# A change to a kernel

A Trainium2 kernel in raw Bass. Each change is traced through the code before it is run; then its result is given, and at the end why.

## The inputs

From the reference program:

~~~python
kernel_name = 'mk_gnn_resnorm_d4_gnn_r32_f7b516'
~~~

The reference program's inputs, by name, type and shape:

~~~text
x: float32 [50000, 128]
src: int32 [50000]
dst: int32 [50000]
edge_attr_3: float32 [50000, 3]
edge_attr_64: float32 [50000, 64]
edge_weight: float32 [50000]
L0_gnn_pool_w: float32 [128, 128]
L0_gnn_pool_b: float32 [128]
L0_gnn_lin_w: float32 [128, 128]
L0_gnn_lin_b: float32 [128]
L0_gnn_bias: float32 [128]
L1_gnn_Ws: float32 [4, 128, 128]
L1_gnn_bs: float32 [4, 128]
L1_gnn_gammas: float32 [4, 128]
L1_gnn_betas: float32 [4, 128]
L1_gnn_lin1_w: float32 [128, 128]
L1_gnn_lin1_b: float32 [128]
L2_gnn_W_up0: float32 [32, 32]
L2_gnn_W_up1: float32 [32, 32]
L2_gnn_mlp_w0: float32 [8, 64]
L2_gnn_mlp_b0: float32 [64]
L2_gnn_mlp_w1: float32 [64, 64]
L2_gnn_mlp_b1: float32 [64]
L2_gnn_mlp_w2: float32 [64, 128]
L2_gnn_mlp_b2: float32 [128]
L2_gnn_W_out0: float32 [64, 32]
L2_gnn_W_out1: float32 [64, 32]
L3_gnn_W1: float32 [64, 128]
L3_gnn_b1: float32 [128]
L3_gnn_W2: float32 [128, 128]
L3_gnn_b2: float32 [128]
~~~

## The kernel

This version passes the check below. Parts that the changes do not touch are left out, as marked.

~~~python
from contextlib import ExitStack
import concourse.bass as bass
from concourse import mybir
P = 128
D = 128
N = 50000
TILES = 392
NP = TILES * P
TPC = 4
CW = TPC * P
C = TILES // TPC
ROWS = NP + 2 * P
EXT = D + 2
LANES = 2
# ... lines 15 to 20 left out
I32 = mybir.dt.int32
# ... lines 22 to 27 left out
        self.sem = ctx.enter_context(nc.semaphore(name))
        self.base = 0
    def at(self, count):
        return count + self.base
RING = 4
class Chunk:
    def __init__(self, turn, lap):
        self.turn, self.lap = turn, lap
        self.k = RING * turn + lap
        self.slot = lap % 2
        self.round = RING // 2 * turn + lap // 2
# ... lines 39 to 44 stand in the diff
def paced(eng, step):
    for lap in range(RING):
        step(Chunk(0, lap))
    with eng.Fori(1, TURNS) as i:
        for lap in range(RING):
            step(Chunk(i, lap))
    for c in TAIL:
        step(c)
def skewed(eng, early, late):
    early(Chunk(0, 0))
    for lap in range(1, RING):
        early(Chunk(0, lap))
        late(Chunk(0, lap - 1))
    with eng.Fori(1, TURNS) as i:
        for lap in range(RING):
# ... lines 60 to 65 left out
def early_chunk(k, ring=2):
    return isinstance(k, int) and k < ring
def rows_of(table, k, width=D):
    return table[bass.ds(k * CW, CW), 0:width].rearrange("(t p) d -> p t d", p=P)
def build(nc, a, out):
    with ExitStack() as ctx:
        def sb(name, shape, dt=F32):
            return ctx.enter_context(nc.sbuf_tensor(name, shape, dt))
# ... lines 74 to 99 left out
        pos_i = sb("pos_i", [P, TILES], I32)
# ... lines 101 to 105 left out
        ident = sb("ident", [P, P])
# ... lines 107 to 110 left out
        lane = sb("lane", [P, 1])
# ... lines 112 to 128 left out
        h2s = sb("h2s", [64, 2, CW])
# ... lines 130 to 132 left out
        gat = sb("gat", [P, RING, TPC, EXT])
        idx = sb("idx", [P, RING, TPC], I32)
        xin = sb("xin", [P, 2, CW])
        brd = sb("brd", [P, 2, CW])
        sca = sb("sca", [P, 2, CW])
        tmp = sb("tmp", [P, 2, CW])
        res = sb("res", [P, 2, TPC, EXT])
        dev = sb("dev", [P, 2, 2, CW])
        sml = sb("sml", [P, 2, 64])
        scn = sb("scn", [P, 2, CW])
        row1 = sb("row1", [1, 2, CW])
# ... lines 144 to 150 stand in the diff
        got = [signal(f"got{i}") for i in range(RING)]
        idx_ready = signal("idx_ready")
        ld = [signal(f"ld{i}") for i in range(2)]
        stored = [signal(f"stored{i}") for i in range(2)]
# ... lines 155 to 157 left out
        pe_t = signal("pe_t")
# ... lines 159 to 161 left out
        act_r = signal("act_r")
# ... lines 163 to 165 left out
        x_a = signal("x_a")
        x_b = signal("x_b")
        x_c = signal("x_c")
        x_d = signal("x_d")
        x_e = signal("x_e")
        x_f = signal("x_f")
        zeroed = signal("zeroed")
        act_e = signal("act_e")
        x_g = signal("x_g")
        x_h = signal("x_h")
        x_i = signal("x_i")
        x_j = signal("x_j")
        lanes = [signal(f"lane{i}") for i in range(LANES)]
        sort_load, sort_key, sort_got, sort_put, sort_tile, sort_step, sort_run, sort_sum, sort_move = (
            signal("sort_" + name) for name in ("load", "key", "got", "put", "tile", "step", "run", "sum", "move"))
        turn = {e: ctx.enter_context(nc.semaphore(f"turn_{e}")) for e in ("pool", "dve", "act", "pe", "sp")}
# ... lines 182 to 188 left out
        def hold(eng, name):
            eng.sem_inc(turn[name], 1)
        def first(k):
            return isinstance(k, int) and k == 0
        def pool_ready(pool, c, index, freed, per=1):
            if not early_chunk(c.k, RING):
                pool.wait_ge(freed.sem, freed.at(per * (c.k - RING + 1)))
                hold(pool, "pool")
            pool.tensor_copy(idx[:, c.lap, :], index[:, bass.ds(c.k * TPC, TPC)]).then_inc(idx_ready.sem, 1)
# ... lines 198 to 211 left out
        def wait_got(eng, c):
            eng.wait_ge(got[c.lap].sem, got[c.lap].at(16 * TPC * c.turn + 16 * TPC))
        def wait_loads(eng, slot, n, each):
            eng.wait_ge(ld[slot].sem, ld[slot].at(16 * each * n + 16 * each))
        def tiles(ap):
            return ap.rearrange("p (t d) -> p t d", t=TPC)
        with nc.Block() as block:
            @block.gpsimd
            def _(pool):
# ... lines 221 to 224 left out
                for m, op, step, mult in ((ident, ALU.not_equal, -1, 1), (below, ALU.is_ge, 1, -1),
                                          (above, ALU.is_ge, -1, 1)):
                    pool.affine_select(out=m[:], in_=m[:], compare_op=op, fill=1.0, base=0,
                                       pattern=[[step, P]], channel_multiplier=mult).then_inc(pool_link.sem, 1)
                pool.tensor_copy(lane[:], idx[:, 0, 0:1]).then_inc(pool_link.sem, 1)
# ... lines 230 to 297 left out
        with nc.Block() as block:
            @block.gpsimd
            def _(pool):
                pool.wait_ge(dve_link.sem, f_base)
                flag = pool.value_load(unsorted, min_val=0, max_val=1)
                with pool.If(flag > 0):
# ... lines 304 to 306 left out
                    with pool.Fori(0, TILES) as t:
                        pool.dma_start(keys, a["dst_row"][bass.ds(t * P + 1, P)].partition_broadcast(P))\
                            .then_inc(sort_load.sem, 16)
                        pool.tensor_copy(key_of, dst_i[:, bass.ds(t, 1)]).then_inc(sort_key.sem, 1)
# ... lines 311 to 504 left out
        pe_t.base = 3
# ... lines 506 to 557 left out
        hot = lrg[:, 0:4096].bitcast(BF16).rearrange("p (s t q v) -> p s t q v", s=2, t=TPC, q=4)
        iota_i = lrg[:, 4096:4352].bitcast(I32)
        iota_b = lrg[:, 4352:4480].bitcast(BF16)
        key_i = lrg[:, 4480:4480 + 4 * TILES].bitcast(I32).rearrange("p (q t) -> p q t", q=4)
        key_f = lrg[:, 6048:6048 + 4 * TILES].rearrange("p (q t) -> p q t", q=4)
# ... lines 563 to 565 left out
        with nc.Block() as block:
# ... lines 567 to 583 left out
            def _(pe):
                for b in (6, 7):
                    pe.matmul(ps[b][:], zer[0:1, 0:P], zer[0:1, :], start=True, stop=False, skip_group_check=True)
                def turn_rows(c):
# ... lines 588 to 594 left out
                    mm.then_inc(pe_t.sem, 1)
                def out_rows(c):
                    k, slot, n = c.k, c.slot, c.round
                    pe.wait_ge(dve_s.sem, dve_s.at(k + 1))
                    if not early_chunk(k):
                        pe.wait_ge(act_r.sem, act_r.at(k - 1))
# ... lines 601 to 607 left out
                def late(c):
# ... lines 609 to 615 left out
                    pe.wait_ge(x_i.sem, x_i.at(16 * k + 16))
# ... lines 617 to 624 left out
                    mm.then_inc(x_g.sem, 1)
# ... lines 626 to 634 left out
                pe.wait_ge(act_r.sem, act_r.at(C))
# ... lines 636 to 640 left out
            def _(act):
                def evacuate(c):
                    k, slot, n = c.k, c.slot, c.round
                    act.wait_ge(pe_t.sem, pe_t.at(k + 1))
# ... lines 645 to 647 left out
                    act.activation(xin[:, slot, :], ps[slot][:], ACT.Copy).then_inc(act_x.sem, 1)
# ... lines 649 to 656 left out
                def finish(c):
# ... lines 658 to 662 left out
                    act.activation(res[:, slot, :, 0:D], tiles(ps[4 + slot][:]), ACT.Copy).then_inc(act_r.sem, 1)
                    act.wait_ge(act_r.sem, act_r.at(k + 1))
                    hold(act, "act")
                    act.dma_start(rows_of(t_agg, k), res[:, slot, :, 0:D]).then_inc(stored[slot].sem, 16)
# ... lines 667 to 680 left out
                for s in range(2):
                    act.wait_ge(stored[s].sem, stored[s].at(8 * C))
            @block.vector
            def _(dve):
# ... lines 685 to 689 left out
                                                          ALU.arith_shift_right))
                link(dve, dve_link, dve.tensor_copy(key_f[:], key_i[:]))
                dve.wait_ge(pool_link.sem, i_base + 1)
# ... lines 693 to 698 stand in the diff
                        dve.wait_ge(dve_s.sem, dve_s.at(k))
                    hold(dve, "dve")
                    dve.tensor_tensor(tmp[:, 0, :], sca[:, slot, :], brd[:, slot, :], ALU.mult).then_inc(x_b.sem, 1)
                    dve.wait_ge(x_b.sem, x_b.at(k + 1))
                    dve.wait_ge(x_c.sem, x_c.at(k + 1))
                    if not early_chunk(k):
                        dve.wait_ge(pe_o.sem, pe_o.at(k - 1))
                    hold(dve, "dve")
# ... lines 707 to 719 stand in the diff
                link(dve, dve_link, dve.tensor_scalar(cs, ps[6][:], 1.0, None, ALU.max))
                link(dve, dve_link, dve.tensor_copy(cd, ps[7][:]))
                link(dve, dve_link, dve.memset(t5, 1.0))
                for h in range(2):
                    link(dve, dve_link, dve.tensor_tensor_scan(
                        ep[:, h * 256:(h + 1) * 256], t5[:, 0:256], cd[:, h * 256:(h + 1) * 256], 0.0,
                        ALU.mult, ALU.add))
                link(dve, x_h, dve.tensor_copy(sml[:, 0, 0:2], ep[:, 255:512:256]))
                dve.wait_ge(pe_s.sem, h_base + 1)
                link(dve, dve_link, dve.tensor_copy(sml[:, 0, 2:4], ps[3][:, 0:2]))
                for h in range(2):
                    link(dve, dve_link, dve.tensor_scalar(ep[:, h * 256:(h + 1) * 256], ep[:, h * 256:(h + 1) * 256],
                                                          sml[:, 0, 2 + h:3 + h], -float(NP), ALU.add, ALU.add))
# ... lines 733 to 752 left out
        chunkwise(x_i, per=16)
        chunkwise(pe_t, pe_o, x_a, x_b, x_c, act_x, act_q, act_r, dve_s)
        chunkwise(*ld, *stored, per=8)
        def node_pass(base_rows, agg, stores, extend=False, lanes_in=None):
# ... lines 757 to 760 left out
            with nc.Block() as block:
# ... lines 762 to 766 left out
                def _(sp):
                    def load(c):
# ... lines 769 to 772 left out
                        if lanes_in:
                            for l, table in enumerate(lanes_in):
                                sp.dma_start(tiles(wide[:, slot, l, :]), rows_of(table, k)).then_inc(ld[slot].sem, 16)
                        else:
                            sp.dma_start(tiles(brd[:, slot, :]), rows_of(base_rows, k)).then_inc(ld[slot].sem, 16)
                    paced(sp, load)
                @block.vector
                def _(dve):
                    def stats(c):
# ... lines 782 to 785 left out
                        if not early_chunk(k):
                            dve.wait_ge(act_r.sem, act_r.at(k - 1))
# ... lines 788 to 791 left out
                        else:
                            dve.tensor_tensor(tiles(sca[:, slot, :]), gat[:, c.lap, :, 0:D], tiles(brd[:, slot, :]),
                                              ALU.add).then_inc(x_a.sem, 1)
# ... lines 795 to 804 left out
                    def scales(c):
# ... lines 806 to 808 left out
                        dve.reciprocal(sml[:, slot, 36:40], sml[:, slot, 32:36]).then_inc(x_f.sem, 1)
# ... lines 810 to 816 left out
                def _(act):
# ... lines 818 to 823 left out
                    def normalise(c):
# ... lines 825 to 832 left out
                        for t in range(TPC):
                            op = act.activation(res[:, slot, t, 0:D], sca[:, slot, t * P:(t + 1) * P], ACT.Identity,
                                                bias=sml[:, slot, 40 + t:41 + t], scale=sml[:, slot, 36 + t:37 + t])
                        op.then_inc(act_r.sem, 1)
                        act.wait_ge(act_r.sem, act_r.at(k + 1))
# ... lines 838 to 842 left out
                    for s in range(2):
                        act.wait_ge(stored[s].sem, stored[s].at(8 * C * len(stores)))
# ... lines 845 to 851 left out
        def gcn_pass(l):
            table = t_x1e if l == 0 else t_h[l - 1]
            radial = l == 1
            loads = 1 if l == 0 else 3 if radial else 2
            acc = lrg[:, 0:2 * CW]
            saves = 2 if l == 0 or radial else 1
            freed = x_a if l == 0 else pe_t
            p_base = pe_o.base
            with nc.Block() as block:
# ... lines 861 to 867 left out
                def _(sp):
                    def load(c):
# ... lines 870 to 876 left out
                        sp.dma_start(sq9[:, slot, :], r_sq[:, bass.ds(k * CW, CW)]).then_inc(ld[slot].sem, 16)
                        if radial:
                            sp.dma_start(embs[:, slot, :], r_emb[:, bass.ds(k * CW, CW)]).then_inc(ld[slot].sem, 16)
                        if l:
                            sp.dma_start(brd[:, slot, :], r_ns.rearrange("t p -> (t p)")[bass.ds(k * CW, CW)]
                                         .partition_broadcast(P)).then_inc(ld[slot].sem, 16)
                    paced(sp, load)
                @block.tensor
                def _(pe):
                    def turn_rows(c):
# ... lines 887 to 896 stand in the diff
                        else:
                            wait_got(pe, c)
                        if not early_chunk(k):
                            pe.wait_ge(act_x.sem, act_x.at(k - 1))
                            if l == 0:
                                pe.wait_ge(x_d.sem, x_d.at(k - 1))
                        hold(pe, "pe")
                        if l == 0:
                            pe.matmul(ps[7][0:TPC, slot * P:(slot + 1) * P], sml[:, slot, 0:TPC], ident[:],
                                      start=True, stop=True)
                        for t in range(TPC):
                            rows_in = sca[:, slot, t * P:(t + 1) * P] if l == 0 else gat[:, c.lap, t, 0:D]
                            mm = pe.transpose(ps[slot][:, t * P:(t + 1) * P], rows_in, ident[:])
                        mm.then_inc(pe_t.sem, 1)
                    def late(c):
# ... lines 912 to 921 stand in the diff
                        if not early_chunk(k):
                            pe.wait_ge(act_r.sem, act_r.at(k - 1))
                        hold(pe, "pe")
                        for t in range(TPC):
                            pe.matmul(ps[4 + slot][:, t * P:(t + 1) * P], scn[:, slot, t * P:(t + 1) * P],
                                      gcn_w[:, l, :], start=True, stop=False)
                            mm = pe.matmul(ps[4 + slot][:, t * P:(t + 1) * P], sq9[:, slot, t * P:(t + 1) * P],
                                           bias9[:, l, :], start=False, stop=True)
# ... lines 930 to 935 stand in the diff
                                           ones[:, 0:1], start=(t == 0), stop=(t == TPC - 1))
                    mm.then_inc(x_f.sem, 1)
                @block.scalar
                def _(act):
                    def evacuate(c):
                        k, slot, n = c.k, c.slot, c.round
                        if radial:
                            act.wait_ge(x_d.sem, x_d.at(k + 1))
# ... lines 944 to 950 stand in the diff
                            act.wait_ge((dve_s if l == 0 else x_b).sem, (dve_s if l == 0 else x_b).at(k - 1))
                            if l == 0:
                                act.wait_ge(stored[slot].sem, stored[slot].at(16 * saves * n))
                        hold(act, "act")
                        if l == 0:
                            act.activation(nst[:, slot, :], ps[7][0:TPC, slot * P:(slot + 1) * P], ACT.Copy)\
                               .then_inc(x_d.sem, 1)
                            act.wait_ge(x_d.sem, x_d.at(k + 1))
                            hold(act, "act")
                            act.dma_start(r_ns[bass.ds(k * TPC, TPC), :], nst[:, slot, :]).then_inc(stored[slot].sem, 16)
                            act.activation(xin[:, slot, :], ps[slot][:], ACT.Copy).then_inc(act_x.sem, 1)
                        else:
                            act.activation(xin[:, slot, :], ps[slot][:], ACT.Relu, bias=aff[:, l - 1, 1:2],
                                           scale=aff[:, l - 1, 0:1]).then_inc(act_x.sem, 1)
                    def square(c):
                        k, slot, n = c.k, c.slot, c.round
                        act.wait_ge(x_g.sem, x_g.at(k + 1))
                        if not early_chunk(k):
                            act.wait_ge(pe_s.sem, pe_s.at(k - 1))
                        hold(act, "act")
# ... lines 971 to 976 stand in the diff
                        if not early_chunk(k):
                            act.wait_ge(stored[slot].sem, stored[slot].at(16 * saves * n))
                            act.wait_ge(dve_d.sem, dve_d.at(k - 1))
                        hold(act, "act")
                        for t in range(TPC):
                            op = act.activation(res[:, slot, t, 0:D], ps[4 + slot][:, t * P:(t + 1) * P], ACT.Relu,
                                                scale=ndst[:, bass.ds(k * TPC + t, 1)])
                        op.then_inc(act_r.sem, 1)
                        act.wait_ge(act_r.sem, act_r.at(k + 1))
# ... lines 986 to 995 stand in the diff
                    if l < LANES:
                        act.dma_start(t_acc[l][NP:ROWS, :].rearrange("(p r) d -> p (r d)", p=P), zer[:, 0:2 * D])\
                           .then_inc(loaded.sem, 16)
                    skewed(act, evacuate, late)
                    square(LAST)
                    if l < LANES:
                        act.wait_ge(loaded.sem, loaded.at(16))
                    for s in range(2):
                        act.wait_ge(stored[s].sem, stored[s].at(8 * saves * C))
                    act.wait_ge(x_e.sem, x_e.at(1))
                    act.activation(sml[:, 1, 4:5], sml[:, 1, 3:4], ACT.Sqrt, bias=epsc[:, 0:1])\
# ... lines 1007 to 1025 stand in the diff
                        if not early_chunk(k):
                            dve.wait_ge(pe_o.sem, pe_o.at(k - 1))
                        if not first(k):
                            dve.wait_ge(dve_s.sem, dve_s.at(k))
                        hold(dve, "dve")
                        if l:
                            dve.tensor_tensor(tmp[:, slot, :], xin[:, slot, :], brd[:, slot, :], ALU.mult)\
# ... lines 1033 to 1035 left out
                        dve.tensor_tensor_scan(scn[:, slot, :], mask[:, bass.ds(k * CW, CW)],
                                               (tmp if l else xin)[:, slot, :],
                                               0.0 if first(k) else scn[:, 1 - slot, CW - 1:CW],
                                               ALU.mult, ALU.add).then_inc(dve_s.sem, 1)
                    def deviate(c):
                        k, slot, n = c.k, c.slot, c.round
                        dve.wait_ge(act_r.sem, act_r.at(k + 1))
# ... lines 1043 to 1050 left out
                        dve.tensor_tensor(tiles(dev[:, slot, 0, :]), tiles(dev[:, slot, 0, :]),
                                          ends[:, bass.ds(k * TPC, TPC)].unsqueeze(2).to_broadcast([P, TPC, D]),
                                          ALU.mult).then_inc(x_g.sem, 1)
                        if not first(k):
                            gather_sums(c.before)
                    def gather_sums(c):
                        k, slot = c.k, c.slot
                        dve.wait_ge(act_q.sem, act_q.at(k + 1))
                        if first(k):
                            dve.wait_ge(x_h.sem, x_h.at(1))
                        else:
                            dve.wait_ge(pe_s.sem, pe_s.at(k))
                        hold(dve, "dve")
# ... lines 1064 to 1069 stand in the diff
                    m = sml[:, 1, :]
                    link(dve, dve_link, dve.tensor_scalar(m[:, 0:2], ps[6][:, 0:2], 1.0 / N, None, ALU.mult))
                    link(dve, dve_link, dve.tensor_tensor(m[:, 2:3], m[:, 0:1], m[:, 0:1], ALU.mult))
# ... lines 1073 to 1075 left out
                    link(dve, dve_link, dve.tensor_tensor(aff[:, l, 0:1], m[:, 5:6], w["gamT"][:, l:l + 1], ALU.mult))
                    link(dve, dve_link, dve.tensor_scalar(m[:, 6:7], w["bsT"][:, l:l + 1], 0.0, m[:, 0:1],
                                                          ALU.max, ALU.add))
                    link(dve, dve_link, dve.tensor_tensor(m[:, 7:8], m[:, 6:7], aff[:, l, 0:1], ALU.mult))
# ... lines 1080 to 1101 left out
        with nc.Block() as block:
            @block.sync
            def _(sp):
                def load(c):
                    k, slot, n = c.k, c.slot, c.round
                    if not early_chunk(k):
                        sp.wait_ge(pe_t.sem, pe_t.at(L1 * (k - 1)))
# ... lines 1109 to 1113 left out
            def _(pe):
                def turn_rows(c):
                    k, slot, n = c.k, c.slot, c.round
                    wait_loads(pe, slot, n, L1)
                    for l in range(L1):
# ... lines 1119 to 1123 left out
                        mm.then_inc(pe_t.sem, 1)
                def late(c):
                    k, slot, n = c.k, c.slot, c.round
                    pe.wait_ge(dve_s.sem, dve_s.at(k + 1))
                    if not early_chunk(k):
                        pe.wait_ge(act_r.sem, act_r.at(k - 1))
# ... lines 1130 to 1138 left out
            def _(act):
                def normed(c):
                    k, slot, n = c.k, c.slot, c.round
                    for l in range(L1):
                        act.wait_ge(pe_t.sem, pe_t.at(L1 * k + l + 1))
                        if l == 0 and not early_chunk(k):
                            act.wait_ge(x_a.sem, x_a.at(2 * (k - 1)))
                        hold(act, "act")
                        act.activation(hfm[:, slot, l, :], ps[l][:], ACT.Relu, bias=aff[:, l, 1:2],
                                       scale=aff[:, l, 0:1]).then_inc(act_x.sem, 1)
                def finish(c):
# ... lines 1150 to 1154 left out
                    act.activation(res[:, slot, :, 0:D], tiles(ps[4 + slot][:]), ACT.Relu).then_inc(act_r.sem, 1)
                    act.wait_ge(act_r.sem, act_r.at(k + 1))
                    hold(act, "act")
                    act.dma_start(rows_of(t_agg, k), res[:, slot, :, 0:D]).then_inc(stored[slot].sem, 16)
                skewed(act, normed, finish)
                for s in range(2):
                    act.wait_ge(stored[s].sem, stored[s].at(8 * C))
# ... lines 1162 to 1182 left out
        chunkwise(x_a, per=2)
# ... lines 1184 to 1191 left out
        with nc.Block() as block:
# ... lines 1193 to 1196 left out
            def _(sp):
                def load(c):
# ... lines 1199 to 1204 left out
                    sp.dma_start(h2s[:, slot, :], r_h2[:, bass.ds(k * CW, CW)]).then_inc(ld[slot].sem, 16)
                    for c in range(4):
                        sp.dma_start(brd[32 * c:32 * c + 32, slot, :],
                                     r_y[c, bass.ds(k * CW, CW)].partition_broadcast(32)).then_inc(ld[slot].sem, 16)
                paced(sp, load)
            @block.tensor
            def _(pe):
                def early(c):
# ... lines 1213 to 1219 left out
                    mm.then_inc(pe_t.sem, 1)
                def out_rows(c):
                    k, slot, n = c.k, c.slot, c.round
                    pe.wait_ge(dve_s.sem, dve_s.at(2 * k + 2))
                    if not first(k):
                        pe.wait_ge(act_r.sem, act_r.at(k))
# ... lines 1226 to 1232 left out
                def late(c):
                    k, slot, n = c.k, c.slot, c.round
                    pe.wait_ge(act_x.sem, act_x.at(k + 1))
                    if not first(k):
                        pe.wait_ge(x_d.sem, x_d.at(k))
# ... lines 1238 to 1245 left out
                    pe.matmul(ps[4][:], w["mlp_w2A"][:], h2s[:, slot, :], start=True, stop=True).then_inc(pe_s.sem, 1)
                    pe.matmul(ps[6][:], w["w_ss"][:], xin[:, slot, :], start=True, stop=True).then_inc(x_a.sem, 1)
                    pe.matmul(ps[5][:], w["mlp_w2B"][:], h2s[:, slot, :], start=True, stop=True).then_inc(pe_s.sem, 1)
                    pe.wait_ge(x_b.sem, x_b.at(k + 1))
                    hold(pe, "pe")
                    pe.matmul(ps[7][:], w["w_dot"][:], vy, start=False, stop=True,
                              skip_group_check=True).then_inc(zeroed.sem, 1)
# ... lines 1253 to 1257 left out
            def _(act):
                def early(c):
                    k, slot, n = c.k, c.slot, c.round
                    act.wait_ge(pe_t.sem, pe_t.at(k + 1))
# ... lines 1262 to 1264 left out
                    act.activation(xin[:, slot, :], ps[slot][:], ACT.Copy).then_inc(act_x.sem, 1)
                def finish(c):
# ... lines 1267 to 1271 left out
                    act.activation(res[:, slot, :, 0:D], tiles(ps[3][:]), ACT.Copy,
                                   scale=1.0 / (32.0 ** 0.5 * 8.0 * 16.0)).then_inc(act_r.sem, 1)
                    act.wait_ge(act_r.sem, act_r.at(k + 1))
                    hold(act, "act")
                    act.dma_start(rows_of(t_agg, k), res[:, slot, :, 0:D]).then_inc(stored[slot].sem, 16)
                def late(c):
# ... lines 1278 to 1282 left out
                    act.activation(wA, ps[4][:], ACT.Identity, bias=w["mlp_b2A"][:, 0:1]).then_inc(dve_d.sem, 1)
                    act.wait_ge(pe_s.sem, pe_s.at(2 * k + 2))
                    if not first(k):
                        act.wait_ge(x_d.sem, x_d.at(k))
                    hold(act, "act")
                    act.activation(wB, ps[5][:], ACT.Identity, bias=w["mlp_b2B"][:, 0:1]).then_inc(dve_d.sem, 1)
# ... lines 1289 to 1292 left out
                for s in range(2):
                    act.wait_ge(stored[s].sem, stored[s].at(8 * C))
            @block.vector
            def _(dve):
                def step(c):
# ... lines 1298 to 1300 left out
                    if not first(k):
                        dve.wait_ge(zeroed.sem, zeroed.at(k))
                    hold(dve, "dve")
                    dve.tensor_tensor(vy, ps[7][:], brd[:, slot, :], ALU.mult).then_inc(x_b.sem, 1)
# ... lines 1305 to 1309 left out
                    dve.tensor_tensor(mA, ps[6][:], wA, ALU.mult).then_inc(act_e.sem, 1)
                    dve.wait_ge(act_e.sem, act_e.at(k + 1))
                    hold(dve, "dve")
                    dve.tensor_tensor(mA, mA, brd[:, slot, :], ALU.mult).then_inc(x_c.sem, 1)
# ... lines 1314 to 1318 left out
                    dve.tensor_tensor_scan(sA[slot], here, mA, 0.0 if first(k) else sA[1 - slot][:, CW - 1:CW],
                                           ALU.mult, ALU.add).then_inc(dve_s.sem, 1)
                    dve.wait_ge(zeroed.sem, zeroed.at(k + 1))
                    dve.wait_ge(dve_d.sem, dve_d.at(2 * k + 2))
                    hold(dve, "dve")
                    dve.tensor_tensor(mB, ps[7][:], wB, ALU.mult).then_inc(x_d.sem, 1)
                    dve.wait_ge(x_d.sem, x_d.at(k + 1))
                    hold(dve, "dve")
                    dve.tensor_tensor_scan(sB[slot], here, mB, 0.0 if first(k) else sB[1 - slot][:, CW - 1:CW],
                                           ALU.mult, ALU.add).then_inc(dve_s.sem, 1)
                paced(dve, step)
        gathered()
        chunkwise(pe_t, pe_o, x_b, x_c, x_d, act_x, act_r, act_e, zeroed)
        chunkwise(x_a, pe_s, dve_d, dve_s, per=2)
# ... lines 1333 to 1347 stand in the diff
            @block.gpsimd
            def _(pool):
                def scatter(c):
                    k, slot = c.k, c.slot
                    pool.wait_ge(act_r.sem, act_r.at(k + 1))
                    pool.wait_ge(x_d.sem, x_d.at(k + 1))
# ... lines 1354 to 1356 left out
                def scatter_tile(c, t):
                    lane, lap = t % LANES, t // LANES
                    if not (first(c.k) and lap == 0):
# ... lines 1360 to 1367 stand in the diff
                    pool_ready(pool, c, dst_i, x_b)
                    pool.wait_ge(act_r.sem, act_r.at(b.k + 1))
                    pool.wait_ge(x_d.sem, x_d.at(b.k + 1))
# ... lines 1371 to 1374 left out
                for lap in range(2):
                    pool_gather(pool, Chunk(0, lap), t_x3, dst_i, D, x_b)
                for lap in range(2, RING):
                    ahead(Chunk(0, lap))
                with pool.Fori(1, TURNS) as i:
                    for lap in range(RING):
                        ahead(Chunk(i, lap))
# ... lines 1382 to 1385 left out
                for lane in range(LANES):
                    pool.wait_ge(lanes[lane].sem, lanes[lane].at(16 * TPC // LANES * C))
            @block.sync
            def _(sp):
                def load(c):
                    k, slot, n = c.k, c.slot, c.round
                    if not early_chunk(k):
                        sp.wait_ge(pe_t.sem, pe_t.at(k - 1))
# ... lines 1394 to 1396 left out
                    sp.dma_start(att[:, slot, :], a["edge_attr"][:, bass.ds(k * CW, CW)]).then_inc(ld[slot].sem, 16)
# ... lines 1398 to 1401 left out
            def _(pe):
                def filt1(c):
# ... lines 1404 to 1408 left out
                    pe.matmul(ps[slot][:], w["W1"][:], att[:, slot, :], start=True, stop=True).then_inc(pe_t.sem, 1)
                def dedupe(c):
# ... lines 1411 to 1413 left out
                    if not early_chunk(k):
                        pe.wait_ge(act_r.sem, act_r.at(k - 1))
# ... lines 1416 to 1420 left out
                def late(c):
                    k, slot, n = c.k, c.slot, c.round
                    pe.wait_ge(x_e.sem, x_e.at(k + 1))
                    if not early_chunk(k):
                        pe.wait_ge(x_i.sem, x_i.at(k - 1))
# ... lines 1426 to 1432 left out
                    if not first(k):
                        dedupe(c.before)
                skewed(pe, filt1, late)
                dedupe(LAST)
            @block.scalar
            def _(act):
                def soft1(c):
                    k, slot, n = c.k, c.slot, c.round
                    act.wait_ge(x_g.sem, x_g.at(k + 1))
# ... lines 1442 to 1444 left out
                    hold(act, "act")
                    act.activation(f1[slot], f1[slot], ACT.Ln, bias=half[:, 0:1], scale=0.5).then_inc(act_x.sem, 1)
# ... lines 1447 to 1457 stand in the diff
                        summed(c.before)
                    act.wait_ge(x_h.sem, x_h.at(k + 1))
# ... lines 1460 to 1463 left out
                    act.activation(f2[slot], f2[slot], ACT.Ln, bias=half[:, 0:1], scale=0.5).then_inc(x_f.sem, 1)
                act.preload_act_table_set("natural_log_exp_and_others")
                skewed(act, soft1, late)
                summed(LAST)
            @block.vector
            def _(dve):
                link(dve, dve_link, dve.tensor_copy(src_f, esrc_i[:]))
                link(dve, dve_link, dve.tensor_scalar(away, src_f, -1.0, lane[:, 0:1], ALU.mult, ALU.add))
                link(dve, dve_link, dve.tensor_scalar(sml[:, 0, 63:64], w["b1"][:], -LOG2, None, ALU.add))
                def early(c):
                    k, slot, n = c.k, c.slot, c.round
                    dve.wait_ge(pe_t.sem, pe_t.at(k + 1))
# ... lines 1476 to 1478 left out
                    dve.tensor_scalar(f1[slot], ps[slot][:], w["b1"][:, 0:1], 40.0, ALU.add, ALU.min)\
                       .then_inc(x_g.sem, 1)
# ... lines 1481 to 1483 left out
                    if not first(k):
                        dve.wait_ge(x_d.sem, x_d.at(k))
                    hold(dve, "dve")
                    dve.tensor_tensor(tiles(eqs[slot]), tiles(srow[slot]),
                                      esrc_i[:, bass.ds(k * TPC, TPC)].unsqueeze(2).to_broadcast([P, TPC, P]),
                                      ALU.is_equal).then_inc(x_a.sem, 1)
                    dve.wait_ge(x_a.sem, x_a.at(k + 1))
                    hold(dve, "dve")
                    dve.tensor_tensor(tiles(eqb), tiles(eqs[slot]), below[:].unsqueeze(1).to_broadcast([P, TPC, P]),
                                      ALU.mult).then_inc(x_c.sem, 1)
                    dve.wait_ge(x_c.sem, x_c.at(4 * k + 1))
                    hold(dve, "dve")
                    dve.tensor_reduce(sml[:, slot, 0:TPC], tiles(eqb), AX, ALU.max).then_inc(x_c.sem, 1)
                    dve.wait_ge(x_c.sem, x_c.at(4 * k + 2))
                    hold(dve, "dve")
                    dve.tensor_tensor(sml[:, slot, 8:8 + TPC], sml[:, slot, 0:TPC], away[:, bass.ds(k * TPC, TPC)],
                                      ALU.mult).then_inc(x_c.sem, 1)
                    dve.wait_ge(x_c.sem, x_c.at(4 * k + 3))
                    hold(dve, "dve")
# ... lines 1503 to 1513 stand in the diff
                                             op0=ALU.add, op1=ALU.max).then_inc(x_e.sem, 1)
                def late(c):
# ... lines 1516 to 1520 left out
                def message(c):
# ... lines 1522 to 1526 left out
                    dve.scalar_tensor_tensor(out=msg[slot], in0=ps[2 + slot][:], scalar=-LOG2, in1=f2[slot],
                                             op0=ALU.add, op1=ALU.max).then_inc(x_i.sem, 1)
                    dve.wait_ge(x_i.sem, x_i.at(k + 1))
# ... lines 1530 to 1605 left out
~~~

## The check

Each version is built for the chip and then run in the instruction-level simulator with its race detector on. The run must end, and the outputs must be finite and agree with the reference within bounds. A version can fail by a data race, a semaphore race, a deadlock, NaN or inf, wrong values, a read of memory that it has not written, or a refusal by the build. The simulator fills memory that was never written with NaN and refuses most reads of bytes that still belong to an earlier tile.

## Change 1, to the kernel above

~~~diff
--- before.py
+++ after.py
@@ -39,6 +39,9 @@
     @property
     def before(self):
         return Chunk(self.turn, self.lap - 1) if self.lap else Chunk(self.turn - 1, RING - 1)
+    @property
+    def after(self):
+        return Chunk(self.turn, self.lap + 1) if self.lap < RING - 1 else Chunk(self.turn + 1, 0)
 TURNS = C // RING
 TAIL = [Chunk(TURNS, lap) for lap in range(C % RING)]
 LAST = TAIL[-1]
@@ -144,7 +147,7 @@
         nst = sb("nst", [TPC, 2, P])
         embs = sb("embs", [8, 2, CW])
         att = sb("att", [64, 2, CW])
-        sidx = sb("sidx", [P, 2, TPC], I32)
+        sidx = sb("sidx", [P, RING, TPC], I32)
         lrg = sb("lrg", [P, 5 * 2048])
         ps = [ctx.enter_context(nc.psum_tensor(f"ps{i}", [P, CW], F32)) for i in range(8)]
         loaded = signal("loaded")
@@ -693,6 +696,13 @@
                 link(dve, dve_link, dve.tensor_copy(iota_b, iota_i))
                 def scan(c):
                     k, slot, n = c.k, c.slot, c.round
+                    if not early_chunk(k):
+                        dve.wait_ge(x_g.sem, x_g.at(k - 1))
+                        hold(dve, "dve")
+                    for t in range(TPC):
+                        for q in range(4):
+                            dve.tensor_scalar(hot[:, slot, t, q, :], iota_b, key_f[:, q, bass.ds(k * TPC + t, 1)],
+                                              None, ALU.is_equal).then_inc(x_i.sem, 1)
                     wait_loads(dve, slot, n, 1)
                     dve.wait_ge(act_q.sem, act_q.at(k + 1))
                     if not first(k):
@@ -707,13 +717,6 @@
                     dve.tensor_tensor_scan(scn[:, slot, :], neg[slot], tmp[:, 0, :],
                                            0.0 if first(k) else scn[:, 1 - slot, CW - 1:CW],
                                            ALU.add, ALU.max).then_inc(dve_s.sem, 1)
-                    if not early_chunk(k):
-                        dve.wait_ge(x_g.sem, x_g.at(k - 1))
-                        hold(dve, "dve")
-                    for t in range(TPC):
-                        for q in range(4):
-                            dve.tensor_scalar(hot[:, slot, t, q, :], iota_b, key_f[:, q, bass.ds(k * TPC + t, 1)],
-                                              None, ALU.is_equal).then_inc(x_i.sem, 1)
                 paced(dve, scan)
                 dve.wait_ge(x_g.sem, x_g.at(C))
                 cs, cd, ep, z, t5 = (work[:, i, :] for i in range(5))
@@ -887,10 +890,10 @@
                         k, slot, n = c.k, c.slot, c.round
                         if radial:
                             wait_loads(pe, slot, n, loads)
-                            if not first(k):
-                                pe.wait_ge(x_i.sem, x_i.at(k))
+                            if not early_chunk(k):
+                                pe.wait_ge(x_i.sem, x_i.at(k - 1))
                             hold(pe, "pe")
-                            pe.matmul(ps[2][0:64, :], w["mlp_w0"][:], embs[:, slot, :], start=True, stop=True)\
+                            pe.matmul(ps[2 + slot][0:64, :], w["mlp_w0"][:], embs[:, slot, :], start=True, stop=True)\
                               .then_inc(x_d.sem, 1)
                         if l == 0:
                             pe.wait_ge(x_a.sem, x_a.at(3 * k + 3))
@@ -912,10 +915,10 @@
                         k, slot, n = c.k, c.slot, c.round
                         if radial:
                             pe.wait_ge(x_i.sem, x_i.at(k + 1))
-                            if not first(k):
-                                pe.wait_ge(x_j.sem, x_j.at(k))
+                            if not early_chunk(k):
+                                pe.wait_ge(x_j.sem, x_j.at(k - 1))
                             hold(pe, "pe")
-                            pe.matmul(ps[3][0:64, :], w["mlp_w1"][:], sca[0:64, slot, :], start=True, stop=True)\
+                            pe.matmul(ps[6 + slot][0:64, :], w["mlp_w1"][:], sca[0:64, slot, :], start=True, stop=True)\
                               .then_inc(zeroed.sem, 1)
                         pe.wait_ge(dve_s.sem, dve_s.at(k + 1))
                         wait_loads(pe, slot, n, loads)
@@ -930,6 +933,8 @@
                         mm.then_inc(pe_o.sem, 1)
                     skewed(pe, turn_rows, late)
                     pe.wait_ge(pe_s.sem, pe_s.at(C))
+                    if radial:
+                        pe.wait_ge(x_j.sem, x_j.at(C))
                     for q in range(2):
                         for t in range(TPC):
                             mm = pe.matmul(ps[6][:, q:q + 1], acc[:, q * CW + t * P:q * CW + (t + 1) * P],
@@ -944,7 +949,7 @@
                             if not early_chunk(k):
                                 act.wait_ge(zeroed.sem, zeroed.at(k - 1))
                             hold(act, "act")
-                            act.activation(sca[0:64, slot, :], ps[2][0:64, :], ACT.Silu, bias=w["mlp_b0"][:, 0:1])\
+                            act.activation(sca[0:64, slot, :], ps[2 + slot][0:64, :], ACT.Silu, bias=w["mlp_b0"][:, 0:1])\
                                .then_inc(x_i.sem, 1)
                         act.wait_ge(pe_t.sem, pe_t.at(k + 1))
                         if not early_chunk(k):
@@ -971,6 +976,13 @@
                         act.activation(dev[:, slot, 1, :], dev[:, slot, 0, :], ACT.Square).then_inc(act_q.sem, 1)
                     def late(c):
                         k, slot, n = c.k, c.slot, c.round
+                        if radial:
+                            act.wait_ge(zeroed.sem, zeroed.at(k + 1))
+                            if not early_chunk(k):
+                                act.wait_ge(stored[slot].sem, stored[slot].at(16 * saves * n))
+                            hold(act, "act")
+                            act.activation(h2s[:, slot, :], ps[6 + slot][0:64, :], ACT.Silu, bias=w["mlp_b1"][:, 0:1])\
+                               .then_inc(x_j.sem, 1)
                         if not first(k):
                             square(c.before)
                         act.wait_ge(pe_o.sem, pe_o.at(k + 1))
@@ -986,10 +998,6 @@
                         hold(act, "act")
                         act.dma_start(rows_of(t_h[l], k), res[:, slot, :, 0:D]).then_inc(stored[slot].sem, 16)
                         if radial:
-                            act.wait_ge(zeroed.sem, zeroed.at(k + 1))
-                            hold(act, "act")
-                            act.activation(h2s[:, slot, :], ps[3][0:64, :], ACT.Silu, bias=w["mlp_b1"][:, 0:1])\
-                               .then_inc(x_j.sem, 1)
                             act.wait_ge(x_j.sem, x_j.at(k + 1))
                             hold(act, "act")
                             act.dma_start(r_h2[:, bass.ds(k * CW, CW)], h2s[:, slot, :]).then_inc(stored[slot].sem, 16)
@@ -1007,19 +1015,22 @@
                        .then_inc(act_link.sem, 1)
                 @block.vector
                 def _(dve):
+                    def normed(c):
+                        k, slot, n = c.k, c.slot, c.round
+                        wait_got(dve, c)
+                        if not early_chunk(k):
+                            dve.wait_ge(pe_t.sem, pe_t.at(k - 1))
+                        hold(dve, "dve")
+                        dve.tensor_copy(sml[:, slot, 0:TPC], gat[:, c.lap, :, D]).then_inc(x_a.sem, 1)
+                        dve.tensor_tensor(tiles(sca[:, slot, :]), gat[:, c.lap, :, 0:D],
+                                          gat[:, c.lap, :, D:D + 1].to_broadcast([P, TPC, D]), ALU.mult)\
+                           .then_inc(x_a.sem, 1)
+                        dve.tensor_copy(pos_i[:, bass.ds(k * TPC, TPC)], gat[:, c.lap, :, D + 1])\
+                           .then_inc(x_a.sem, 1)
                     def scan(c):
                         k, slot, n = c.k, c.slot, c.round
-                        if l == 0:
-                            wait_got(dve, c)
-                            if not early_chunk(k):
-                                dve.wait_ge(pe_t.sem, pe_t.at(k - 1))
-                            hold(dve, "dve")
-                            dve.tensor_copy(sml[:, slot, 0:TPC], gat[:, c.lap, :, D]).then_inc(x_a.sem, 1)
-                            dve.tensor_tensor(tiles(sca[:, slot, :]), gat[:, c.lap, :, 0:D],
-                                              gat[:, c.lap, :, D:D + 1].to_broadcast([P, TPC, D]), ALU.mult)\
-                               .then_inc(x_a.sem, 1)
-                            dve.tensor_copy(pos_i[:, bass.ds(k * TPC, TPC)], gat[:, c.lap, :, D + 1])\
-                               .then_inc(x_a.sem, 1)
+                        if l == 0 and c is not LAST:
+                            normed(c.after)
                         dve.wait_ge(act_x.sem, act_x.at(k + 1))
                         if l:
                             wait_loads(dve, slot, n, loads)
@@ -1064,6 +1075,8 @@
                         dve.tensor_tensor(acc, acc, dev[:, slot, :, :].rearrange("p q v -> p (q v)"), ALU.add)\
                            .then_inc(pe_s.sem, 1)
                     dve.memset(acc, 0.0).then_inc(x_h.sem, 1)
+                    if l == 0:
+                        normed(Chunk(0, 0))
                     skewed(dve, scan, deviate)
                     gather_sums(LAST)
                     dve.wait_ge(x_f.sem, x_f.at(1))
@@ -1333,15 +1346,13 @@
         chunkwise(*ld, per=8 * 5)
         chunkwise(*stored, per=8)
         node_pass(t_x2, t_agg, [t_x3, t_acc[0], t_acc[1]])
-        eq = lrg[:, 0:512].rearrange("p (t v) -> p t v", t=TPC)
         eqs = [lrg[:, 1024 * s:1024 * s + CW] for s in range(2)]
         eqb = lrg[:, 512:1024]
         f1 = [lrg[:, 2048 + CW * s:2048 + CW * (s + 1)] for s in range(2)]
         f2 = [lrg[:, 3072 + CW * s:3072 + CW * (s + 1)] for s in range(2)]
         msg = [lrg[:, 4096 + CW * s:4096 + CW * (s + 1)] for s in range(2)]
         srow = [lrg[:, 5120 + CW * s:5120 + CW * (s + 1)].bitcast(I32) for s in range(2)]
-        ab = lrg[:, 6144:6144 + CW]
-        ex = lrg[:, 6656:6656 + CW]
+        summed_rows = dev[:].rearrange("p a b (t d) -> p (a b) t d", d=D)
         src_f = lrg[:, 8192:8192 + TILES]
         away = lrg[:, 8704:8704 + TILES]
         with nc.Block() as block:
@@ -1360,8 +1371,8 @@
                         pool.wait_ge(lanes[lane].sem, lanes[lane].at(16 * (TPC // LANES * c.k + lap)))
                         hold(pool, "pool")
                     pool.indirect_dma_start(t_acc[lane],
-                                            bass.IndirectOffsetOnAxis(ap=sidx[:, c.slot, t:t + 1], axis=0),
-                                            res[:, c.slot, t, 0:D], None, compute_op=ALU.add)\
+                                            bass.IndirectOffsetOnAxis(ap=sidx[:, c.lap, t:t + 1], axis=0),
+                                            summed_rows[:, c.lap, t, :], None, compute_op=ALU.add)\
                         .then_inc(lanes[lane].sem, 16)
                 def ahead(c):
                     b = c.before.before
@@ -1447,11 +1458,11 @@
                 def summed(c):
                     k, slot, n = c.k, c.slot, c.round
                     act.wait_ge(pe_o.sem, pe_o.at(k + 1))
-                    if not early_chunk(k):
+                    if not early_chunk(k, RING):
                         for lane in range(LANES):
-                            act.wait_ge(lanes[lane].sem, lanes[lane].at(16 * TPC // LANES * (k - 1)))
+                            act.wait_ge(lanes[lane].sem, lanes[lane].at(16 * TPC // LANES * (k - RING + 2)))
                     hold(act, "act")
-                    act.activation(res[:, slot, :, 0:D], tiles(ps[4 + slot][:]), ACT.Copy).then_inc(act_r.sem, 1)
+                    act.activation(summed_rows[:, c.lap, :, :], tiles(ps[4 + slot][:]), ACT.Copy).then_inc(act_r.sem, 1)
                 def late(c):
                     k, slot, n = c.k, c.slot, c.round
                     if not first(k):
@@ -1503,11 +1514,11 @@
                     dve.tensor_tensor(sml[:, slot, 16:16 + TPC], sml[:, slot, 8:8 + TPC],
                                       src_f[:, bass.ds(k * TPC, TPC)], ALU.add).then_inc(x_c.sem, 1)
                     dve.wait_ge(x_c.sem, x_c.at(4 * k + 4))
-                    if not early_chunk(k):
+                    if not early_chunk(k, RING):
                         for lane in range(LANES):
-                            dve.wait_ge(lanes[lane].sem, lanes[lane].at(16 * TPC // LANES * (k - 1)))
-                    hold(dve, "dve")
-                    dve.tensor_copy(sidx[:, slot, :], sml[:, slot, 16:16 + TPC]).then_inc(x_d.sem, 1)
+                            dve.wait_ge(lanes[lane].sem, lanes[lane].at(16 * TPC // LANES * (k - RING + 1)))
+                    hold(dve, "dve")
+                    dve.tensor_copy(sidx[:, c.lap, :], sml[:, slot, 16:16 + TPC]).then_inc(x_d.sem, 1)
                     dve.wait_ge(act_x.sem, act_x.at(k + 1))
                     hold(dve, "dve")
                     dve.scalar_tensor_tensor(out=f1[slot], in0=ps[slot][:], scalar=sml[:, 0, 63:64], in1=f1[slot],
~~~

### Trace

1. Hunks in order.
- `Chunk.after` is added.
- `sidx` grows to RING laps.
- In the first scan pass the `hot` compares move ahead of `wait_loads`.
- Radial `turn_rows`: `ps[2]` becomes `ps[2 + slot]`, and the wait becomes `x_i.at(k - 1)`.
- Radial `late`: `ps[3]` becomes `ps[6 + slot]`, and the wait becomes `x_j.at(k - 1)`.
- PE tail: `x_j.at(C)` is added before `ps[6]` sums.
- ACT reads `ps[2 + slot]`; the `h2s` activation moves to the head of `late`.
- DVE, l == 0: `normed` is split out and run one chunk ahead through `c.after`.
- Last scatter pass: `eq`, `ab`, `ex` go; `summed_rows` over `dev` replaces `res`; the lanes waits become RING deep.

2. `after`. C = 98, TURNS = 24, TAIL = chunks 96 and 97. `Chunk(0, 3).after` is Chunk(1, 0), k = 4; at i = 23, lap 3, it gives Chunk(24, 0), k = 96; chunk 96 gives 97. `c is not LAST` is an identity test; it stops chunk 97 if the unprinted tail of `skewed` walks the TAIL objects as `paced` does. Each chunk then gets `normed` once.

3. `hot` moved. Can scan(k) now block itself? It waits `x_g.at(k - 1)`, that is PE `late(k - 2)`, before producing `dve_s` number k + 1. `late(k - 2)` is partly left out; the printed `out_rows` asks `dve_s.at(k + 1)` of its own chunk, which for k - 2 is k - 1, already made by scan(k - 2). PE still waits `x_i.at(16 * k + 16)`, and there are still 16 increments per chunk. No cycle shows. `iota_b` is written through `link` just before the first compare; the body of `link` is left out.

4. Radial banks. Chunk 2 writes `ps[2]` after `x_i.at(1)`, the ACT read of chunk 0. Chunk 3 writes `ps[3]` after `x_i.at(2)`. `ps[6 + slot]` at chunk k waits `x_j.at(k - 1)`, so chunk k - 2 was read. Transposes use banks 0 and 1, outputs 4 and 5. The final `ps[6]` sums come after `x_j.at(C)`. Each double buffer is a whole bank (512 fp32), so overlap between slots is harmless.

5. `h2s`. Radial has saves = 2, so 32 per chunk on `stored[slot]`. Chunk 2, n = 1, waits 32: both stores of chunk 0. Chunk 97, n = 48, waits 1536, which is 48 chunks. The store still follows `x_j.at(k + 1)`.
Can ACT `late(k)` deadlock on `zeroed.at(k + 1)`? PE `late(k)` needs `x_i.at(k + 1)` from ACT `evacuate(k)` and `x_j.at(k - 1)` from ACT `late(k - 2)`, both earlier on ACT. PE `late(k - 1)` before it needs `dve_s.at(k)`, from scan(k - 1), and `act_r.at(k - 2)`. All of these are earlier, so it proceeds.

6. `normed` buffers. normed(k + 1) overwrites `sca` and `sml` of slot (k + 1) % 2 after `pe_t.at(k)`, so the transposes and small matmul of chunk k - 1 are done; PE matmuls complete in order. `x_a` stays at three per chunk, and PE waits `x_a.at(3 * k + 3)`. SBUF is sound.

7. What went away when `normed` left its place? Formerly normed(k) stood in scan(k), behind scan(k - 1) with its `dve.wait_ge(act_x.sem, act_x.at(k + 1))`, in value `act_x.at(k)` for chunk k - 1. So PE `turn_rows(k)`, which waits `x_a.at(3 * k + 3)`, ran after ACT had finished evacuating chunk k - 1. Now normed(k) runs at the head of scan(k - 1), before that wait.
Which PSUM accesses depended on it? PE writes `ps[7][0:TPC, slot * P:(slot + 1) * P]`, and ACT reads the same expression into `nst`. Both slots lie in one tensor [P, 512] fp32, which is one 2 KiB bank, at partitions 0 to 3, one quadrant.

8. First trips at l == 0. DVE: normed(0) brings x_a to 3; scan(0) then runs normed(1), which waits only for `got[1]`, bringing x_a to 6. PE: `turn_rows(0)` writes `ps[7][0:4, 0:128]`, transposes to `ps[0]`, pe_t = 1. ACT `evacuate(0)` waits `pe_t.at(1)`, then reads `ps[7][0:4, 0:128]`. PE `turn_rows(1)` waits x_a 6; chunk 1 is early, so neither the `act_x` nor the `x_d` wait applies; it writes `ps[7][0:4, 128:256]`. Nothing orders that write against the ACT read.

9. Middle trip, k = 50. `turn_rows(50)` waits `act_x.at(49)` and `x_d.at(49)`, which cover the reads of chunks 0 to 48. x_a 153 comes from normed(50), which waits `pe_t.at(49)` and, through DVE order, scan(48)'s `act_x.at(49)`. The read of chunk 49 is covered by none of these. It starts after `pe_t.at(50)`, when PE is free to write the other half of `ps[7]`.
The last trip, k = 97, has the same gap against chunk 96. Do disjoint columns save it? The Trainium skill's PSUM page says a different address in the same bank and quadrant still collides, a TensorE write against a ScalarE read included, and that the hardware does not arbitrate.

10. Scatter pass. `sidx` of chunk 4 waits lanes 16 * 2 * 1 = 32, so chunk 0 is scattered. `summed` of chunk 4 waits 64, chunks 0 and 1: stricter than lap reuse needs. Pool scatters chunk k - 3 in `ahead(k - 1)`, needing `act_r.at(k - 2)`, already given. For k = 97 the waits are 32 * 94 and 32 * 95, both reached by chunks scattered earlier. `summed_rows` is [P, 4, 4, 128] over `dev`, each row 128 contiguous fp32, legal for ACT and DMA. Whether unprinted lines still use `eq`, `ab` or `ex` cannot be seen.

11. Weighing. The radial double buffer, `h2s`, `hot` and scatter changes hold on the printed lines. The fault that stands is `ps[7]` at l == 0: running `normed` ahead drops the only ordering between the PE write of one chunk and the ACT read of the chunk before, in one bank and quadrant. It exists from chunk 1 onward, and the timing invites overlap. The forecast is a data race by PSUM bank conflict; the doubt is whether the detector takes disjoint columns of one bank as a conflict, since the bytes themselves are disjoint.

Verdict before the run: it fails with a data race (chance of passing: 30 in 100).

### Result

The version failed with a data race.

~~~text
PsumBankConflict: PSUM bank conflict (core 0): PE WRITE(ps7) and the earlier Activation READ(ps7) both use PSUM bank 7, partitions 0-31, and nothing orders them: the earlier instruction is Activation instruction #1281 and engine PE is only synchronized with Activation instructions through #1279.
Prior Instruction I-3916 : ACT Activation out=[dt.float32@nst_set:[[256, 4], [1, 128]]] in=[dt.float32@ps7_set:[[512, 4], [1, 128]], 0, 1, 0] func=ActivationFunctionType.Copy  update:S[x_d]++1
Current Instruction I-3630 :  PE Matmult out=[dt.float32@ps7_set+128:[[512, 4], [1, 128]]] in=[dt.float32@ident_set:[[128, 128], [1, 128]], dt.float32@sml_set+64:[[128, 128], [1, 4]]] start_tensor_calc=True stop_tensor_calc=True tile_size=(128, 32) tile_position=(0, 0) 
~~~

## Trying a fix

Steps 7 to 9 found it: PE's write of `ps7_set+128` is `turn_rows(1)`, and Activation #1281, updating `x_d`, is chunk 0's `nst` read; PE knows Activation only through #1279. The repair can make each `ps[7]` write wait for the preceding chunk's read, from chunk 1 onward.

~~~diff
--- before.py
+++ after.py
@@ -902,6 +902,6 @@
                         if not early_chunk(k):
                             pe.wait_ge(act_x.sem, act_x.at(k - 1))
-                            if l == 0:
-                                pe.wait_ge(x_d.sem, x_d.at(k - 1))
+                        if l == 0 and not first(k):
+                            pe.wait_ge(x_d.sem, x_d.at(k))
                         hold(pe, "pe")
                         if l == 0:
~~~

`x_d.at(k)` counts the `nst` reads through chunk k - 1, so no write of bank 7 meets one, and `normed` stays ahead. ACT `evacuate(k - 1)` needs `pe_t.at(k)` and earlier work, all issued before `turn_rows(k)`, so no cycle shows. The printed banks of the other passes are separate or waited for. The risk is a later fault, in the radial or scatter pass, that the stop at chunk 1 hid. Chance of passing: 80 in 100.

The patched version passed the check.

The run bears out that ordering chunk k behind `x_d.at(k)` closes the bank conflict; the patched version was not run on a chip. `normed` stays ahead. Given up is the overlap of `turn_rows(k)`, transposes included, with the preceding `nst` read; a bank per slot would also part them. "chunk 0's `nst` read" is likely, not stated: the message names no chunk. The other hunks passed only together.

## Why change 1 failed

The deciding rule is in the Trainium skill's PSUM page: two engines must be ordered per bank and quadrant, disjoint columns included. By that page an overlap on a chip raises PSUM_COLLISION and can corrupt the read.

Before the change, `scan(k - 1)`'s `act_x` wait stood ahead of chunk k's copies, so `x_a.at(3 * k + 3)` also told PE that ACT had read chunk k - 1.

The trace in hindsight. Steps 7 and 8 decided it, and both hold.

Step 11's doubt, "whether the detector takes disjoint columns of one bank as a conflict", is settled: it does.

Steps 2, 3 and 10 leaned partly on left-out lines: the tail of `skewed`, the body of `link` with part of PE `late`, and any remaining use of `eq`, `ab` or `ex`. The patched version passed with those changes in place. Step 1's "the lanes waits become RING deep" fits `sidx` only: `summed` waits for `k - RING + 2` chunks, one more than that, as step 10 reckons. The trace named no second fault, and the run showed none.

To carry over. When a producer is moved ahead on its engine, list the waits it used to stand behind and check which accesses they ordered. Between two engines, disjoint columns of one PSUM bank still need an order where they share a quadrant.
